# A change to a kernel

A Trainium2 kernel in raw Bass. Each change is traced through the code before it is run; then its result is given, and at the end why.

## The inputs

From the reference program:

~~~python
kernel_name = 'mk_xattn_ffn_d2_seqx_r8_2a8dde'
~~~

The reference program's inputs, by name, type and shape:

~~~text
x: float32 [2, 512, 128]
ctx_1024: float32 [2, 154, 128]
mask_BxS2_bk0: bool [2, 154]
L0_xattn_Wq: float32 [128, 128]
L0_xattn_bq: float32 [128]
L0_xattn_Wk: float32 [128, 128]
L0_xattn_bk: float32 [128]
L0_xattn_Wv: float32 [128, 128]
L0_xattn_bv: float32 [128]
L0_xattn_Wo: float32 [128, 128]
L0_xattn_bo: float32 [128]
L0_xattn_gamma: float32 [128]
L0_xattn_beta: float32 [128]
L0_ffn_wf: float32 [128, 128]
L0_ffn_uf: float32 [128, 128]
L0_ffn_bf: float32 [128]
L0_ffn_wi: float32 [128, 128]
L0_ffn_ui: float32 [128, 128]
L0_ffn_bi: float32 [128]
L0_ffn_wc: float32 [128, 128]
L0_ffn_uc: float32 [128, 128]
L0_ffn_bc: float32 [128]
L0_ffn_wo: float32 [128, 128]
L0_ffn_uo: float32 [128, 128]
L0_ffn_bo: float32 [128]
L0_ffn_in_c: float32 [128]
L1_xattn_Wq: float32 [128, 128]
L1_xattn_bq: float32 [128]
L1_xattn_Wkv: float32 [128, 256]
L1_xattn_bkv: float32 [256]
L1_xattn_Wo: float32 [128, 128]
L1_xattn_bo: float32 [128]
L1_ffn_Wg: float32 [128, 8]
L1_ffn_bg: float32 [8]
L1_ffn_W1: float32 [8, 128, 256]
L1_ffn_b1: float32 [8, 256]
L1_ffn_W2: float32 [8, 256, 128]
L1_ffn_b2: float32 [8, 128]
~~~

## The kernel

This version passes the check below. Parts that the changes do not touch are left out, as marked.

~~~python
from contextlib import ExitStack
import concourse.bass as bass
from concourse import mybir
P = 128
NB = 2
NJ = 4
T = NJ * P
TK = 154
KB = 32
TKP = P + KB
KR = TK - P
H = 16
HD = P // H
HG = 4
HQ = H // HG
GW = 32
E = 8
HC = 2
EPS_LN = 1e-5
EPS_DEN = 1e-6
MASKED = -1.75 * 2.0 ** 127
QK_SCALE = float(HD) ** -0.5
QB = HG * HD
ROW_ONE = 3 * QB
# ... lines 25 to 30 stand in the diff
U8 = mybir.dt.uint8
U32 = mybir.dt.uint32
ALU = mybir.AluOpType
ACT = mybir.ActivationFunctionType
AX = mybir.AxisListType
W_FFN = ("wf", "wi", "wc", "uf", "ui", "uc", "wo", "uo")
C_BQ0, C_BF, C_BI, C_BC, C_INC, C_BOF, C_BK1, C_BQ1, C_B1 = 0, 1, 2, 3, 4, 5, 6, 7, 8
N_COLS = C_B1 + E * HC
R_BO0, R_GAMMA, R_BETA, R_BO1, R_BG = 0, P, 2 * P, 3 * P, 4 * P
R_BK0, R_BV0, R_BV1 = R_BG + E, R_BG + E + P, R_BG + E + 2 * P
N_ROWS = R_BV1 + P
LN_X, LN_R, LN_X1, LN_X2, LN_X3 = range(5)
N_LN = 5
NJ_DVE = 2
# ... lines 45 to 55 left out
def two_blocks(nc, x, ctxt, mask, w_ctx, w_l0, w_ffn, w_l1, cols, rows, w1, w2, b2, out):
    with ExitStack() as ctx:
        def sb(name, shape, dt=F32):
            return ctx.enter_context(nc.sbuf_tensor(name, shape, dt))
        bank = [ctx.enter_context(nc.psum_tensor(f"bank{i}", [P, 512], F32)) for i in range(8)]
        def sem(name):
            return ctx.enter_context(nc.semaphore(name))
        x_t = sb("x_t", [P, NB, NJ, P])
        ctx_t = sb("ctx_t", [P, NB, TKP])
        ctx_rep = sb("ctx_rep", [P, NB, HG, KB])
        mask_u = sb("mask_u", [1, NB, TKP], U8)
        wc_s = sb("wc_s", [P, 4 * P])
        w0_s = sb("w0_s", [P, 2 * P])
        wf_s = sb("wf_s", [P, 8 * P])
        w3_s = sb("w3_s", [P, 2 * P + E])
        col = sb("col", [P, N_COLS])
# ... lines 72 to 77 left out
        w2_l = sb("w2_l", [P, E, HC, P], F32R)
        b1_t = sb("b1_t", [E * HC, P])
        b2_s = sb("b2_s", [3 * E, P])
# ... lines 81 to 91 stand in the diff
        iota_f = sb("iota_f", [P, E])
        bq0_1 = sb("bq0_1", [P, 1])
# ... lines 94 to 111 left out
        a_n = sb("a_n", [P, NB, NJ, P])
# ... lines 113 to 133 left out
        x2 = x_t
        x2_bo = x_beta
        s_n = a_n
        s_f = a_f
        q1 = q_m
        q_r1 = q_e
        NH = 2 * HC
        NEC = 3
        pair = sb("pair", [P, 2 * (NH + NEC), T], F32R)
        hid_h, hid_l = pair[:, 0:NH], pair[:, NH:2 * NH]
        ec_h, ec_l = pair[:, 2 * NH:2 * NH + NEC], pair[:, 2 * NH + NEC:]
        keys = pair[:, 0:12].rearrange("p (b n) t -> p b (n t)", b=NB)
        kz = keys[:, :, 0:H * TKP].rearrange("p b (q g k) -> p b q g k", q=HQ, g=HG)
# ... lines 147 to 157 stand in the diff
        nmax = sb("nmax", [P, NB, HQ, NJ, HG])
        nm_r1 = sb("nm_r1", [P, NB, HQ, NJ, HG])
# ... lines 160 to 187 left out
        ld_ctx = sem("ld_ctx")
        ld_row = sem("ld_row")
        ld_col = sem("ld_col")
        ld_mask = sem("ld_mask")
        ld_b2 = sem("ld_b2")
        ld_w0 = sem("ld_w0")
        ld_wf = sem("ld_wf")
        ld_w3 = sem("ld_w3")
        ld_w1 = sem("ld_w1")
        w1_based = sem("w1_based")
        ld_b1 = sem("ld_b1")
        b1_ready = sem("b1_ready")
        ld_w2 = sem("ld_w2")
        pool_step = sem("pool_step")
        consts_ready = sem("consts_ready")
        dve_step = sem("dve_step")
        eps_ready = sem("eps_ready")
        a_bo_ready = sem("a_bo_ready")
        r_ready = sem("r_ready")
# ... lines 207 to 219 stand in the diff
        pad_ready = sem("pad_ready")
        mask_pad = sem("mask_pad")
        ctx_rep_ready = sem("ctx_rep_ready")
        var_ready = sem("var_ready")
        mean_ready = sem("mean_ready")
        rstd_ready = sem("rstd_ready")
# ... lines 226 to 232 stand in the diff
        k0_ready = sem("k0_ready")
        v0_ready = sem("v0_ready")
        v1_ready = sem("v1_ready")
# ... lines 236 to 240 left out
        a_ready_act = sem("a_ready_act")
# ... lines 242 to 258 left out
        cell_ready = sem("cell_ready")
# ... lines 260 to 264 left out
        s_ready = sem("s_ready")
# ... lines 266 to 274 stand in the diff
        nm_tr = sem("nm_tr")
        nm_f_ready = sem("nm_f_ready")
# ... lines 277 to 286 left out
        x2_bo_ready = sem("x2_bo_ready")
# ... lines 288 to 318 left out
        ST = (0, 1, 6)
# ... lines 320 to 338 stand in the diff
            return min(len(ITEMS), ALONE + a * sum(PER_UNIT) + sum(PER_UNIT[:i]))
# ... lines 340 to 349 left out
        def item_bank(kind, m):
            return bank[ITEM_BANK[ITEMS.index((kind, m))]]
        def spread_bank(n):
            return XP[1][1] if n < 2 or n >= E else XP[0][1]
        def pv_done(u):
            return u // (HG + 1) * 2 + (2 if u % (HG + 1) == HG else 1)
        block = ctx.enter_context(nc.Block())
        @block.sync
# ... lines 358 to 363 stand in the diff
            sp.dma_start(w3_s[:], w_l1).then_inc(ld_w3, 16)
            for p in range(3):
                sp.dma_start(b2_s[p * E:(p + 1) * E], b2).then_inc(ld_b2, 16)
            sp.dma_start(w1_s[:], w1.rearrange("e d h -> d e h")).then_inc(ld_w1, 16)
            sp.dma_start(w1_first[:], w1[:, 0, :].partition_broadcast(P)).then_inc(ld_w1, 16)
            sp.dma_start(w2_s[:], w2.rearrange("e (c p) d -> p e c d", p=P)).then_inc(ld_w2, 16)
            sp.wait_ge(w1_based, 4)
            sp.wait_ge(b1_ready, 1)
            sp.dma_start(w1_s[0:1].rearrange("q e (c p) -> q (e c) p", c=HC), b1_t[:]).then_inc(ld_b1, 16)
            for k, (b, tiles, _) in enumerate(OUT):
                sp.wait_ge(res_ready, k + 1)
                sp.dma_start(out[b].rearrange("(p j) d -> p j d", j=NJ)[:, tiles], res[:, b, tiles]).then_inc(stored, 16)
            sp.wait_ge(stored, 16 * len(OUT))
        @block.gpsimd
        def _(pool):
            steps = [0]
            def link(ins):
                steps[0] += 1
                ins.then_inc(pool_step, 1)
                pool.wait_ge(pool_step, steps[0])
# ... lines 384 to 388 left out
            pool.iota(iota_u[:], pattern=[[1, E]], base=0, channel_multiplier=0).then_inc(consts_ready, 1)
            pool.wait_ge(consts_ready, 3)
# ... lines 391 to 398 left out
            def weight_lo(k):
                pool.wait_ge(w_hi, k + 1)
                w, h, lo = (w2_s, w2_h, w2_l) if k < 4 else (w1_s, w1_h, w1_l)
                s = slice(2 * (k % 4), 2 * (k % 4) + 2)
                pool.tensor_tensor(lo[:, s], w[:, s], h[:, s].bitcast(F32), ALU.subtract).then_inc(w_lo, 1)
# ... lines 404 to 429 stand in the diff
                add_rows(y_t, a_n, R_BO0, b, a_bo_ready)
            pool.wait_ge(ld_w1, 32)
# ... lines 432 to 445 stand in the diff
                                        bv[:, 0].rearrange("p (h d) -> p h d", d=HD), ALU.add))
                for g in range(HG):
                    q = slice(KB * g, KB * g + KB)
                    whole = v1[q, b, 1].rearrange("p (q g d) -> p q g d", g=HG, d=HD)[:, :, g]
# ... lines 450 to 482 stand in the diff
                                   ALU.subtract).then_inc(ec_lo, 1)
            def one_row(b):
# ... lines 485 to 497 left out
        def _(act):
# ... lines 499 to 502 left out
            def copy_out(src, dst, ready, n, done):
                act.wait_ge(ready, n)
                nc.scalar.activation(dst, src, ACT.Copy).then_inc(done, 1)
            def weight_hi(k):
                act.wait_ge(ld_w2 if k < 4 else ld_b1, 16)
                w, h = (w2_s, w2_h) if k < 4 else (w1_s, w1_h)
                s = slice(2 * (k % 4), 2 * (k % 4) + 2)
                nc.scalar.activation(h[:, s], w[:, s], ACT.Copy).then_inc(w_hi, 1)
# ... lines 511 to 514 left out
            def normalise(n, b, src, dst, ready, first=NJ_DVE):
                act.wait_ge(mean_rstd_ready, n * NB + b + 1)
                for j in range(first, NJ):
                    last = nc.scalar.activation(dst[:, b, j], src(b, j), ACT.Identity,
                                                bias=mean_rstd[:, n, b, j:j + 1], scale=rstd[:, n, b, j:j + 1])
                last.then_inc(ready, 1)
# ... lines 521 to 523 left out
            def query_exp(b):
                act.wait_ge(q0_mm, b + 1)
                if b == 0:
                    act.wait_ge(bq0_ready, 1)
# ... lines 528 to 530 left out
                nc.scalar.activation(q_e[:, b], q_m[:, b], ACT.Exp, scale=-1.0).then_inc(q0_exp, 1)
            def denominator(b):
                act.wait_ge(kv0_ready, b + 1)
                act.wait_ge(q0_ready, b + 1)
                nc.scalar.activation(den[:, b], q0[:, b], ACT.Identity, bias=eps_den[:],
# ... lines 536 to 546 stand in the diff
            denominator(0)
            query_exp(1)
            values_out(0)
            values_out(1)
# ... lines 551 to 571 stand in the diff
                    copy_out(bank[6][:], z_f[:, 0], z_tr, 1, z_f_ready)
            for step in range(NB):
                bias = gate0 if step == 0 else gate1
                for g in range(3):
                    if step == 0 and g == 2:
                        copy_out(bank[7][:], z_f[:, 1], z_tr, 2, z_f_ready)
# ... lines 578 to 596 stand in the diff
                copy_out(src, q_s[ROW_ONE:ROWS_ALL, b, q], nm_tr, m + 1, nm_f_ready)
            def item(i):
# ... lines 599 to 606 stand in the diff
                act.wait_ge(st_mm, u + 1)
# ... lines 608 to 610 left out
            def group_out(m):
                b, hq = divmod(m, HQ)
                act.wait_ge(pv_mm, pv_done(b * UPB + hq * (HG + 1) + HG))
                nc.scalar.activation(o_ev[b][hq], bank[PV][:], ACT.Copy).then_inc(o_ev_ready, 1)
# ... lines 615 to 628 left out
            def scaled_hi(n):
                act.wait_ge(ec_ready, n + 1)
                nc.scalar.activation(ec_h[:, n % NEC], ec[:, n % NEC], ACT.Copy).then_inc(ec_hi, 1)
            def hidden(n, c):
                g = n * HC + c
                act.wait_ge(h1_mm, g + 1)
                if g >= NH:
                    act.wait_ge(y_mm, (g - NH) // HC + 1)
                nc.scalar.activation(hid_h[:, g % NH], bank[RING[g % 4]][:], ACT.Relu).then_inc(hid_hi, 1)
            for b in range(NB):
# ... lines 639 to 652 stand in the diff
                    group_out(m)
# ... lines 654 to 674 left out
        def _(pe):
# ... lines 676 to 679 left out
            pe.wait_ge(ld_ctx, 32)
# ... lines 681 to 688 left out
            pe.wait_ge(consts_ready, 3)
            for b in range(NB):
                pe.wait_ge(a_ready, b + 1)
# ... lines 692 to 699 stand in the diff
                pe.wait_ge(k0_ready, b + 1)
# ... lines 701 to 706 stand in the diff
            def numerator(b):
# ... lines 708 to 710 left out
            def project(b):
                pe.wait_ge(u_ready, b + 1)
                for j in range(NJ):
# ... lines 714 to 743 stand in the diff
                    mm = pe.matmul(bank[3 * step + g][:], wf_s[:, g * P:(g + 1) * P], z_f[:, step],
                                   start=True, stop=step == 0)
# ... lines 746 to 752 stand in the diff
            for b in range(NB):
                pe.wait_ge(gates_act, b + 1)
                pe.matmul(bank[b][:], wf_s[:, 6 * P:7 * P], z_f[:, b], start=True, stop=False)
            pe.wait_ge(cell_ready, 1)
# ... lines 757 to 760 left out
            pe.wait_ge(cell_ready, 2)
# ... lines 762 to 769 left out
            pe.wait_ge(ld_w3, 16)
            def turn_in(b):
# ... lines 772 to 788 stand in the diff
                          q_s[0:ROWS_SCORE, b, q, j * P:(j + 1) * P], kz[0:ROWS_SCORE, b, q, g:g + 2, 0:TK],
                          start=True, stop=True).then_inc(score_mm, 1)
            def max_turn(m):
                b, q = divmod(m, HQ)
                pe.wait_ge(nm_parts, m + 1)
                to = item_bank("max", m)[ROW_ONE:ROWS_ALL, 0:T // 2].bitcast(BF16)
                for j in range(NJ):
                    last = pe.transpose(to[:, j * P:(j + 1) * P], nm_part[:, b, q, j], ident_b[:])
# ... lines 797 to 808 stand in the diff
                pe.wait_ge(nm_f_ready, b * HQ + hq + 1)
# ... lines 810 to 812 left out
                pe.matmul(bank[ST[u % 3]][:], stack, q_s[0:ROWS_ALL, b, hq], start=True, stop=True).then_inc(st_mm, 1)
# ... lines 814 to 874 left out
            def comb_spread(n):
# ... lines 876 to 881 stand in the diff
                pe.matmul(bank[spread_bank(n)][:], pick_e[:, e], comb_f[:, b], start=True, stop=True)\
# ... lines 883 to 949 left out
        def _(dve):
            steps = [0]
            def link(ins):
                steps[0] += 1
                ins.then_inc(dve_step, 1)
                dve.wait_ge(dve_step, steps[0])
            def ln_stats(n, b, src):
# ... lines 957 to 962 left out
                dve.tensor_scalar(vare[:, n, b], mv[:, n, b, :, 1], EPS_LN, None, ALU.add).then_inc(var_ready, 1)
                dve.tensor_scalar(neg_mean[:, n, b], mv[:, n, b, :, 0], -1.0, None, ALU.mult).then_inc(mean_ready, 1)
# ... lines 965 to 972 left out
                return ap.rearrange("p (j d) -> p j d", j=NJ)
# ... lines 974 to 982 stand in the diff
            dve.wait_ge(ld_ctx, 32)
            for g in range(HG):
                last = dve.tensor_copy(ctx_rep[:, :, g], ctx_t[:, :, P:TKP])
            last.then_inc(ctx_rep_ready, 1)
# ... lines 987 to 992 stand in the diff
            dve.memset(v_a[:, :, :, HD:HD + 1], 1.0)
# ... lines 994 to 1004 stand in the diff
                dve.tensor_tensor(k0_b[:, b, 0], bank[b][:, 0:P], row[:, R_BK0:R_BK0 + P], ALU.add)
# ... lines 1006 to 1009 left out
                dve.tensor_tensor(v0[:, b, 1, 0:P], bank[2 + b][:, P:2 * P], row[:, R_BV0:R_BV0 + P],
                                  ALU.add).then_inc(v0_ready, 1)
            def keys_phi(b):
                dve.wait_ge(k0_exp, b + 1)
                dve.scalar_tensor_tensor(out=k0[:, b], in0=k0_b[:, b], scalar=1.0, in1=k0_e[:, b],
                                         op0=ALU.add, op1=ALU.max).then_inc(k0_ready, 1)
# ... lines 1016 to 1018 left out
            def queries_phi(b):
                dve.wait_ge(q0_exp, b + 1)
                dve.scalar_tensor_tensor(out=q0[:, b], in0=bank[6 + b][:], scalar=bq0_1[:], in1=q_e[:, b],
                                         op0=ALU.add, op1=ALU.max).then_inc(q0_ready, 1)
# ... lines 1023 to 1025 left out
            def quotient(b):
                dve.wait_ge(rden_ready, b + 1)
                dve.wait_ge(num_mm, b + 1)
                dve.tensor_tensor(u_f[:, b], bank[6 + b][:], rden[:, b], ALU.mult).then_inc(u_ready, 1)
            for b in range(NB):
                ln_apply(LN_X, b, x_t, a_n, NJ_DVE).then_inc(a_ready, 1)
# ... lines 1032 to 1037 stand in the diff
            reciprocal(0)
            state(1)
# ... lines 1040 to 1043 left out
            def residual(b):
                dve.wait_ge(att0_mm, b + 1)
                dve.wait_ge(a_bo_ready, b + 1)
                dve.tensor_tensor(y_t[:, b], by_tile(bank[4 + b][:]), y_t[:, b], ALU.add).then_inc(r_ready, 1)
                dve.wait_ge(r_ready, b + 1)
# ... lines 1049 to 1051 left out
            dve.tensor_tensor(gate0[:, 2:3], bank[1][:, 2:3], col[:, C_BC:C_BC + 1], ALU.add)
            dve.tensor_scalar(gate0[:, 0:1], bank[1][:, 0:1], col[:, C_BF:C_BF + 1], 0.5, ALU.add, ALU.mult)
# ... lines 1054 to 1062 stand in the diff
            for j in range(NJ):
                last = dve.scalar_tensor_tensor(out=r_t[:, 0, j], in0=y_t[:, 0, j],
# ... lines 1065 to 1077 left out
            dve.wait_ge(x_beta_ready, 2)
            link(dve.tensor_tensor(x1[:, 1], r_t[:, 1], x_beta[:, 1], ALU.add))
# ... lines 1080 to 1093 stand in the diff
                    dve.tensor_scalar(g_f[:, 0], g_act[:, 0, 0], 1.0, c0_half[:], ALU.add, ALU.mult)
                else:
                    dve.scalar_tensor_tensor(out=g_f[:, 1], in0=g_act[:, 1, 0], scalar=1.0, in1=cell[:, 0],
                                             op0=ALU.add, op1=ALU.mult)
                dve.wait_ge(gates_act, 3 * step + 3)
                link(dve.scalar_tensor_tensor(out=g_i[:, step], in0=g_act[:, step, 1], scalar=1.0,
                                              in1=g_act[:, step, 2], op0=ALU.add, op1=ALU.mult))
                dve.scalar_tensor_tensor(out=cell[:, step], in0=g_i[:, step], scalar=0.5 if step == 0 else 1.0,
                                         in1=g_f[:, step], op0=ALU.mult, op1=ALU.add).then_inc(cell_ready, 1)
                dve.wait_ge(cell_ready, step + 1)
            for b in range(NB):
                dve.wait_ge(h_tr, b + 1)
                dve.tensor_tensor(x2[:, b], by_tile(bank[6 + b][:]), x1[:, b], ALU.add).then_inc(x2_ready, 1)
                dve.wait_ge(x2_ready, b + 1)
# ... lines 1108 to 1120 stand in the diff
                b, q = divmod(m, HQ)
                j, g = i // 2, i % 2 * 2
                dve.wait_ge(score_mm, n + 1)
                dve.tensor_reduce(nmax[:, b, q, j, g:g + 2],
                                  item_bank("score", n)[:, 0:2 * TK].rearrange("p (h k) -> p h k", k=TK),
                                  AX.X, ALU.max, negate=True).then_inc(max_taken, 1)
                if i == SPM - 1:
                    whole, rest = nmax[:, b, q], nm_r1[:, b, q]
                    part = [nm_part[:, b, q, :, HG * (1 + k):HG * (2 + k)] for k in range(3)]
                    dve.wait_ge(max_taken, n + 1)
# ... lines 1131 to 1133 left out
                    dve.tensor_tensor(part[2], rest, part[1], ALU.subtract).then_inc(nm_parts, 1)
            def tail(b, piece):
# ... lines 1136 to 1171 left out
                elif piece == T_PICK:
# ... lines 1173 to 1190 left out
                    dve.tensor_tensor(comb_part[:, b, :, 2], comb_r[:, b], comb_part[:, b, :, 1],
                                      ALU.subtract).then_inc(comb_ready, 1)
            def scaled(n):
# ... lines 1194 to 1196 left out
                if n >= NEC:
                    dve.wait_ge(h1_mm, (n - NEC + 1) * HC)
                dve.tensor_tensor(ec[:, n % NEC], bank[spread_bank(n)][:], e_f[:, b], ALU.mult).then_inc(ec_ready, 1)
# ... lines 1200 to 1204 left out
            def finish(k):
                b, tiles, to = OUT[k]
# ... lines 1207 to 1220 stand in the diff
                if u in (UNITS_ALL, UNITS_ALL + 2):
                    scaled((u - UNITS_ALL) // 2)
# ... lines 1223 to 1238 left out
def kernel(**inputs):
# ... lines 1240 to 1266 left out
    for name, v in laid.items():
        v = np.ascontiguousarray(v)
        arrays[f"in_{name}"] = v
        args.append(nc.dram_tensor(f"in_{name}", v.shape, mybir.dt.from_np(v.dtype), kind="ExternalInput").ap())
    args.append(nc.dram_tensor("out_x", (NB, T, P), F32, kind="ExternalOutput").ap())
# ... lines 1272 to 1274 left out
~~~

## The check

Each version is built for the chip and then run in the instruction-level simulator with its race detector on. The run must end, and the outputs must be finite and agree with the reference within bounds. A version can fail by a data race, a semaphore race, a deadlock, NaN or inf, wrong values, a read of memory that it has not written, or a refusal by the build. The simulator fills memory that was never written with NaN and refuses most reads of bytes that still belong to an earlier tile.

## Change 1, to the kernel above

~~~diff
--- before.py
+++ after.py
@@ -25,6 +25,10 @@
 ROWS_SCORE = ROW_ONE + 1
 NMW = 4 * HG
 ROWS_ALL = ROW_ONE + NMW
+SEL_K = ((0, ROW_ONE), (2 * QB, ROW_ONE))
+SEL_Q = ((4 * QB, ROWS_SCORE), (3 * QB, ROW_ONE))
+SEL_ON = (0, 1, 4, 6)
+SEL_W = 7 * QB + 1
 F32 = mybir.dt.float32
 F32R = mybir.dt.float32r
 BF16 = mybir.dt.bfloat16
@@ -81,11 +85,12 @@
         b2_r = sb("b2_r", [3 * E, P])
         b2_part = sb("b2_part", [3 * E, 3, P], BF16)
         pick_e = sb("pick_e", [3 * E, E, P], BF16)
+        hot = sb("hot", [3 * E, E])
         ident = sb("ident", [P, P])
         ident_b = sb("ident_b", [P, P], BF16)
         head_of = sb("head_of", [P, HG])
-        bias_q = sb("bias_q", [ROWS_SCORE, HQ])
-        bias_k = sb("bias_k", [ROW_ONE, HQ])
+        one_row = sb("one_row", [ROWS_SCORE, 1])
+        bk1_q = sb("bk1_q", [P, 1])
         exp_warm = sb("exp_warm", [1, 1])
         m_half = sb("m_half", [P, NJ])
         iota_u = sb("iota_u", [P, E], U32)
@@ -147,11 +152,12 @@
         kz_t = keys[:, :, H * TKP:H * TKP + HQ * P].rearrange("p b (q g k) -> p b q g k", q=HQ, g=HG)
         w1_first = prob[:, NB * 3:].rearrange("p n t -> p (n t)").rearrange("p (e h) -> p e h", e=E)
         q_s = sb("q_s", [P, NB, HQ, T], F32R)
-        wq_r = sb("wq_r", [P, HQ, ROWS_SCORE])
-        wk_r = sb("wk_r", [P, HQ, ROW_ONE])
-        ident_r = sb("ident_r", [P, HQ, ROW_ONE])
-        k_f = q_s[:, 1].rearrange("p q t -> p (q t)")[:, 0:NB * HQ * TKP]\
-            .rearrange("p (b q k) -> p b q k", b=NB, q=HQ)
+        q_late = sb("q_late", [P, 2, T], F32R)
+        q_hl = (pair[:, 12:14], q_late)
+        sel = sb("sel", [P, HQ, SEL_W], F32R)
+        k_hl = q_late[:, :, 0:NB * TKP]
+        k_flat = q_s[:, 1].rearrange("p q t -> p (q t)")[:, 0:NB * HQ * TKP]
+        k_f = k_flat.rearrange("p (q b k) -> p b q k", q=HQ, b=NB)
         v1 = k0_m
         v_a = sb("v_a", [P, NB, H, GW])
         v_b = sb("v_b", [P, NB, HQ, HG * GW])
@@ -207,13 +213,17 @@
         bq0_ready = sem("bq0_ready")
         v_pad = sem("v_pad")
         v_ready = sem("v_ready")
+        wk_scaled = sem("wk_scaled")
+        sel_zero = sem("sel_zero")
+        sel_ready = sem("sel_ready")
+        k_hi = sem("k_hi")
+        k_lo = sem("k_lo")
+        k_ones = sem("k_ones")
         kf_ready = sem("kf_ready")
-        k_ones = sem("k_ones")
-        k_lo = sem("k_lo")
         kz_ready = sem("kz_ready")
         head_ready = sem("head_ready")
-        blocks_ready = sem("blocks_ready")
-        bias_ready = sem("bias_ready")
+        hot_ready = sem("hot_ready")
+        pick_ready = sem("pick_ready")
         den_ready = sem("den_ready")
         rden_ready = sem("rden_ready")
         b2_ready = sem("b2_ready")
@@ -226,7 +236,7 @@
         mean_rstd_ready = sem("mean_rstd_ready")
         ctx_a_mm = sem("ctx_a_mm")
         ctx_b_mm = sem("ctx_b_mm")
-        b1_tr = sem("b1_tr")
+        k1_mm = sem("k1_mm")
         k_mm = sem("k_mm")
         k0_neg = sem("k0_neg")
         k0_exp = sem("k0_exp")
@@ -266,9 +276,11 @@
         s_ready_act = sem("s_ready_act")
         s_tr = sem("s_tr")
         s_f_ready = sem("s_f_ready")
-        q_mm = sem("q_mm")
+        q1_mm = sem("q1_mm")
         q_hi = sem("q_hi")
         q_lo = sem("q_lo")
+        q_mm = sem("q_mm")
+        q_ready = sem("q_ready")
         score_mm = sem("score_mm")
         max_taken = sem("max_taken")
         nm_parts = sem("nm_parts")
@@ -320,19 +332,23 @@
         PV = 4
         TB = (2, 3)
         XP = ((4, 5), (2, 3))
-        K_BANK = (3, 7, 4, 5)
+        K_BANK = (0, 2, 3)
+        K_PAIRS = [range(3 * k, min(3 * k + 3, HQ * NB)) for k in range(3)]
         OUT = ((0, slice(0, NJ), XP[0][1]), (1, slice(0, NJ // 2), XP[1][1]), (1, slice(NJ // 2, NJ), XP[0][0]))
         NM = NB * HQ
         SPM = 2 * NJ
-        ITEMS = [("turn", 0), ("query", 0), ("turn", 1), ("query", 1)] + [("score", n) for n in range(SPM)]
+        ITEMS = [("turn", 0), ("proj", 0), ("turn", 1), ("proj", 1), ("query", 0), ("query", 1)]
+        ITEMS += [("score", n) for n in range(SPM)] + [("query", 2), ("max", 0)]
         for m in range(1, NM):
             part = [("score", m * SPM + n) for n in range(SPM)]
-            if m + 1 < NM:
-                part.insert(0 if m == 1 else 4, ("query", m + 1))
-            part.insert(1 if m == 1 else 2, ("max", m - 1))
+            if m + 2 < NM:
+                part.append(("query", m + 2))
+            if m > 1:
+                part.insert(4, ("max", m - 1))
             ITEMS += part
         ITEMS.append(("max", NM - 1))
-        ALONE = ITEMS.index(("max", 0)) + 4
+        FIRST = 6
+        ALONE = ITEMS.index(("max", 0)) + 6
         PER_UNIT = (3, 2, 2, 2, 2)
         def items_upto(u):
             a, i = divmod(u + 1, HG + 1)
@@ -358,6 +374,7 @@
         def _(sp):
             for b in range(NB):
                 sp.dma_start(x_t[:, b], x[b].rearrange("(p j) d -> p j d", j=NJ)).then_inc(ld_x[b], 16)
+            sp.wait_ge(ld_ctx, 32)
             sp.dma_start(row[:], rows.partition_broadcast(P)).then_inc(ld_row, 16)
             sp.dma_start(w0_s[:], w_l0).then_inc(ld_w0, 16)
             sp.dma_start(wf_s[:], w_ffn).then_inc(ld_wf, 16)
@@ -404,26 +421,22 @@
             def add_rows(dst, src, off, b, done):
                 v = row[:, off:off + P].rearrange("p (o d) -> p o d", o=1).broadcast_to([P, NJ, P])
                 pool.tensor_tensor(dst[:, b], src[:, b], v, ALU.add).then_inc(done, 1)
-            def three_blocks(dst, w, scale):
-                for k in range(3):
-                    pool.tensor_scalar(dst[:, :, QB * k:QB * k + QB].rearrange("p q (d g) -> p q d g", g=HG),
-                                       w.rearrange("p (d q g) -> p q d g", q=HQ, g=HG), scale, None, ALU.mult)\
-                        .then_inc(blocks_ready, 1)
-            three_blocks(ident_r, ident[:], 1.0)
-            pool.wait_ge(blocks_ready, 3)
+            pool.wait_ge(sel_zero, 1)
+            for k in SEL_ON:
+                pool.tensor_copy(sel[:, :, QB * k:QB * k + QB].rearrange("p q (d g) -> p q d g", g=HG),
+                                 ident[:].rearrange("p (d q g) -> p q d g", q=HQ, g=HG)).then_inc(sel_ready, 1)
+            link(pool.tensor_tensor(hot[:], ident[0:3 * E, 0:E], ident[0:3 * E, E:2 * E], ALU.add))
+            pool.tensor_tensor(hot[:], hot[:], ident[0:3 * E, 2 * E:3 * E], ALU.add).then_inc(hot_ready, 1)
+            pool.wait_ge(hot_ready, 1)
+            pool.wait_ge(sel_ready, len(SEL_ON))
             pool.memset(k_f[ROW_ONE:ROWS_ALL].bitcast(F32), 1.0).then_inc(k_ones, 1)
             pool.wait_ge(k_ones, 1)
             for b in range(NB):
                 rstd_of(LN_X, b)
-            pool.wait_ge(ld_ctx, 32)
-            three_blocks(wk_r, wc_s[:, 3 * P:4 * P], QK_SCALE)
             pool.wait_ge(ld_row, 16)
             for b in range(NB):
                 pool.wait_ge(ld_x[b], 16)
                 add_rows(x_beta, x_t, R_BETA, b, x_beta_ready)
-            pool.memset(wq_r[:, :, ROW_ONE:ROW_ONE + 1], 0.0)
-            pool.wait_ge(ld_w3, 16)
-            three_blocks(wq_r, w3_s[:, 0:P], 1.0)
             for b in range(NB):
                 pool.wait_ge(a_ready, b + 1)
                 pool.wait_ge(a_ready_act, b + 1)
@@ -432,14 +445,19 @@
             for k in range(4):
                 s = slice(2 * k, 2 * k + 2)
                 pool.tensor_tensor(w1_s[:, s], w1_s[:, s], w1_first[:, s], ALU.subtract).then_inc(w1_based, 1)
-            for k in range(2):
-                weight_lo(k)
+            pool.wait_ge(w1_based, 4)
+            pool.wait_ge(ld_b2, 48)
+            link(pool.tensor_copy(b2_part[:, 0], b2_s[:]))
+            link(pool.tensor_tensor(b2_r[:], b2_s[:], b2_part[:, 0], ALU.subtract))
+            link(pool.tensor_copy(b2_part[:, 1], b2_r[:]))
+            pool.tensor_tensor(b2_part[:, 2], b2_r[:], b2_part[:, 1], ALU.subtract).then_inc(b2_ready, 1)
+            pool.wait_ge(b2_ready, 1)
             for b in range(NB):
                 rstd_of(LN_R, b)
             for b in range(NB):
                 rstd_of(LN_X1, b)
             pool.wait_ge(v_pad, 1)
-            def second_values(b):
+            for b in range(NB):
                 pool.wait_ge(v1_ready, b + 1)
                 bv = row[:, R_BV1:R_BV1 + P].rearrange("p (o d) -> p o d", o=1).broadcast_to([P, 2, P])
                 link(pool.tensor_tensor(v_a[:, b, :, 0:HD], v1[:, b, 0].rearrange("p (h d) -> p h d", d=HD),
@@ -450,33 +468,21 @@
                     link(pool.tensor_tensor(v_b[q, b, :, GW * g:GW * g + HD], whole,
                                             bv[q, 1].rearrange("p (q g d) -> p q g d", g=HG, d=HD)[:, :, g],
                                             ALU.add))
-            second_values(0)
-            pool.wait_ge(kf_ready, HQ + 1)
-            pool.wait_ge(k_lo, HQ)
-            pool.wait_ge(head_ready, 1)
-            for g in range(HG):
-                pool.tensor_scalar(kz[0:ROWS_ALL, :, :, g], k_f[0:ROWS_ALL], head_of[0:ROWS_ALL, g:g + 1],
-                                   1.0, ALU.mult, ALU.mult).then_inc(kz_ready, 1)
-                pool.tensor_scalar(kz_t[0:ROWS_ALL, :, :, g], k_f[0:ROWS_ALL, :, :, P:TKP],
-                                   head_of[0:ROWS_ALL, g:g + 1], 1.0, ALU.mult, ALU.mult).then_inc(kz_ready, 1)
-            second_values(1)
             pool.memset(v_done[:], 0.0).then_inc(v_ready, 1)
+            pool.wait_ge(v_ready, 1)
+            pool.wait_ge(cell_ready, 1)
+            weight_lo(0)
+            weight_lo(1)
+            pool.wait_ge(cell_ready, 2)
+            weight_lo(2)
             for b in range(NB):
                 rstd_of(LN_X2, b)
-            for b in range(NB):
-                add_rows(x2_bo, x2, R_BO1, b, x2_bo_ready)
-            def rows_of(k):
-                return ident[0:3 * E, k * E:(k + 1) * E].rearrange("p (e o) -> p e o", o=1)\
-                    .broadcast_to([3 * E, E, P])
-            link(pool.tensor_tensor(pick_e[:], rows_of(0), rows_of(1), ALU.add))
-            link(pool.tensor_tensor(pick_e[:], pick_e[:], rows_of(2), ALU.add))
-            pool.wait_ge(ld_b2, 48)
-            link(pool.tensor_copy(b2_part[:, 0], b2_s[:]))
-            link(pool.tensor_tensor(b2_r[:], b2_s[:], b2_part[:, 0], ALU.subtract))
-            link(pool.tensor_copy(b2_part[:, 1], b2_r[:]))
-            pool.tensor_tensor(b2_part[:, 2], b2_r[:], b2_part[:, 1], ALU.subtract).then_inc(b2_ready, 1)
-            for k in range(2, 8):
-                weight_lo(k)
+            for m in range(6):
+                pool.wait_ge(nm_parts, m + 1)
+                if m < 5:
+                    weight_lo(3 + m)
+                if m in (1, 5):
+                    add_rows(x2_bo, x2, R_BO1, m // 4, x2_bo_ready)
             def scaled_lo(n):
                 pool.wait_ge(ec_hi, n + 1)
                 pool.tensor_tensor(ec_l[:, n % NEC], ec[:, n % NEC], ec_h[:, n % NEC].bitcast(F32),
@@ -536,11 +542,26 @@
                                      scale=kv0[:, b, P:P + 1]).then_inc(den_ready, 1)
             act.wait_ge(eps_ready, 1)
             nc.scalar.activation(exp_warm[:], eps_den[0:1, :], ACT.Exp)
-            for b in range(NB):
-                normalise(LN_X, b, lambda b, j: x_t[:, b, j], a_n, a_ready_act)
+            act.wait_ge(hot_ready, 1)
+            nc.scalar.activation(pick_e[:], hot[:].rearrange("p (e o) -> p e o", o=1).broadcast_to([3 * E, E, P]),
+                                 ACT.Copy).then_inc(pick_ready, 1)
+            normalise(LN_X, 0, lambda b, j: x_t[:, b, j], a_n, a_ready_act)
+            act.wait_ge(ld_ctx, 32)
+            wk = wc_s[:, 3 * P:4 * P]
+            nc.scalar.activation(wk, wk, ACT.Copy, scale=QK_SCALE).then_inc(wk_scaled, 1)
+            normalise(LN_X, 1, lambda b, j: x_t[:, b, j], a_n, a_ready_act)
+            act.wait_ge(ld_mask, 16)
+            act.wait_ge(mask_pad, 1)
+            act.wait_ge(k_ones, 1)
+            masked = mask_u[:].rearrange("o b (q k) -> o b q k", q=1).broadcast_to([1, NB, HQ, TKP])
+            nc.scalar.activation(k_f[ROW_ONE:ROWS_SCORE], masked, ACT.Copy, scale=MASKED).then_inc(kf_ready, 1)
             key_exp(0)
             copy_out(bank[6][:], a_f[:, 0], a_tr, 1, a_f_ready)
-            copy_out(bank[5][0:E * HC, T - P:T], b1_t[:], b1_tr, 1, b1_ready)
+            act.wait_ge(k1_mm, 1)
+            act.wait_ge(bq0_ready, 1)
+            nc.scalar.activation(k_hl[:, 0], bank[5][:, 0:NB * TKP], ACT.Identity, bias=bk1_q[:],
+                                 scale=1.0).then_inc(k_hi, 1)
+            copy_out(bank[5][0:E * HC, T - P:T], b1_t[:], k1_mm, 1, b1_ready)
             query_exp(0)
             key_exp(1)
             copy_out(bank[7][:], a_f[:, 1], a_tr, 2, a_f_ready)
@@ -551,21 +572,20 @@
             denominator(1)
             act.wait_ge(ld_wf, 16)
             nc.scalar.activation(uo_half[:], wf_s[:, 7 * P:8 * P], ACT.Copy, scale=0.5).then_inc(uo_ready, 1)
-            act.wait_ge(ld_mask, 16)
-            act.wait_ge(mask_pad, 1)
-            act.wait_ge(k_ones, 1)
-            masked = mask_u[:].rearrange("o b (q k) -> o b q k", q=1).broadcast_to([1, NB, HQ, TKP])
-            nc.scalar.activation(k_f[ROW_ONE:ROWS_SCORE], masked, ACT.Copy, scale=MASKED).then_inc(kf_ready, 1)
-            for k in range(8):
-                weight_hi(k)
+            for k, pairs in enumerate(K_PAIRS):
+                n = len(pairs) * TKP
+                copy_out(bank[K_BANK[k]][0:ROW_ONE, 0:n], k_flat[0:ROW_ONE, pairs[0] * TKP:pairs[0] * TKP + n],
+                         k_mm, k + 1, kf_ready)
+            act.wait_ge(head_ready, 1)
+            act.wait_ge(kf_ready, 1 + len(K_PAIRS))
+            for g in range(HG):
+                own = head_of[0:ROWS_ALL, g:g + 1]
+                nc.scalar.activation(kz[0:ROWS_ALL, :, :, g], k_f[0:ROWS_ALL], ACT.Copy, scale=own)\
+                  .then_inc(kz_ready, 1)
+                nc.scalar.activation(kz_t[0:ROWS_ALL, :, :, g], k_f[0:ROWS_ALL, :, :, P:TKP], ACT.Copy, scale=own)\
+                  .then_inc(kz_ready, 1)
             act.wait_ge(r_ready, 2)
             normalise(LN_R, 1, lambda b, j: y_t[:, b, j], y_t, y_ready, 0)
-            act.wait_ge(bias_ready, 1)
-            for q in range(HQ):
-                act.wait_ge(k_mm, q + 1)
-                src = bank[K_BANK[q]][0:ROW_ONE, 0:NB * TKP].rearrange("p (b k) -> p b k", b=NB)
-                nc.scalar.activation(k_f[0:ROW_ONE, :, q], src, ACT.Identity, bias=bias_k[:, q:q + 1],
-                                     scale=1.0).then_inc(kf_ready, 1)
             for b in range(NB):
                 normalise(LN_X1, b, lambda b, j: x1[:, b, j], z_n, z_ready_act)
                 if b == 0:
@@ -578,19 +598,28 @@
                     act.wait_ge(gates_mm, 3 * step + g + 1)
                     nc.scalar.activation(g_act[:, step, g], bank[3 * step + g][:], ACT.Tanh,
                                          bias=bias[:, g:g + 1], scale=1.0 if g == 2 else 0.5).then_inc(gates_act, 1)
+                if step == 0:
+                    for k in range(8):
+                        weight_hi(k)
             for b in range(NB):
                 act.wait_ge(h_mm, b + 1)
                 nc.scalar.activation(h_f[:, b], bank[b][:], ACT.Tanh, bias=col[:, C_BOF:C_BOF + 1],
                                      scale=1.0).then_inc(h_act, 1)
             def turn_out(b):
                 copy_out(item_bank("turn", b)[:], s_f[:, b], s_tr, b + 1, s_f_ready)
-            def query_hi(m):
+            def query_hi(b):
+                act.wait_ge(q1_mm, b + 1)
+                if b == 1:
+                    act.wait_ge(k_mm, len(K_PAIRS))
+                nc.scalar.activation(q_hl[b][:, 0], item_bank("proj", b)[:], ACT.Identity, bias=col[:, C_BQ1:C_BQ1 + 1],
+                                     scale=1.0).then_inc(q_hi, 1)
+            def query_out(m):
                 b, q = divmod(m, HQ)
                 act.wait_ge(q_mm, m + 1)
                 if b == 1:
                     act.wait_ge(kz_ready, 2 * HG)
                 nc.scalar.activation(q_s[0:ROWS_SCORE, b, q], item_bank("query", m)[0:ROWS_SCORE], ACT.Identity,
-                                     bias=bias_q[:, q:q + 1], scale=1.0).then_inc(q_hi, 1)
+                                     bias=one_row[:], scale=1.0).then_inc(q_ready, 1)
             def max_out(m):
                 b, q = divmod(m, HQ)
                 src = item_bank("max", m)[ROW_ONE:ROWS_ALL, 0:T // 2].bitcast(BF16)
@@ -599,8 +628,10 @@
                 kind, m = ITEMS[i]
                 if kind == "turn":
                     turn_out(m)
+                elif kind == "proj":
+                    query_hi(m)
                 elif kind == "query":
-                    query_hi(m)
+                    query_out(m)
                 elif kind == "max":
                     max_out(m)
             def exps(u):
@@ -639,14 +670,14 @@
                 normalise(LN_X2, b, lambda b, j: x2[:, b, j], s_n, s_ready_act)
                 if b == 0:
                     item(0)
-            for i in range(1, 4):
+            for i in range(1, FIRST):
                 item(i)
             for u in range(-1, UNITS_ALL + LAG + 1):
                 if 0 <= u < UNITS_ALL:
                     exps(u)
                 if u < UNITS_ALL:
                     for i in items_after(u):
-                        if i >= 4:
+                        if i >= FIRST:
                             item(i)
                 m, late = divmod(u - LAG - 1, HG + 1)
                 if late == HG and m >= 0:
@@ -692,8 +723,10 @@
                 pe.wait_ge(a_ready_act, b + 1)
                 transposes(bank[6 + b], a_n[:, b], a_tr)
                 if b == 0:
+                    pe.wait_ge(wk_scaled, 1)
+                    pe.matmul(bank[5][:, 0:NB * TKP], wc_s[:, 3 * P:4 * P], ctx_t[:], start=True, stop=True)
                     pe.wait_ge(ld_col, 16)
-                    pe.transpose(bank[5][0:E * HC, T - P:T], col[:, C_B1:C_B1 + E * HC], ident[:]).then_inc(b1_tr, 1)
+                    pe.transpose(bank[5][0:E * HC, T - P:T], col[:, C_B1:C_B1 + E * HC], ident[:]).then_inc(k1_mm, 1)
                 pe.wait_ge(ld_w0, 16)
                 pe.wait_ge(a_f_ready, b + 1)
                 pe.matmul(bank[6 + b][:], w0_s[:, 0:P], a_f[:, b], start=True, stop=True).then_inc(q0_mm, 1)
@@ -701,6 +734,7 @@
                 pe.wait_ge(v0_ready, b + 1)
                 if b == 1:
                     pe.wait_ge(b1_ready, 1)
+                    pe.wait_ge(k_lo, 1)
                 o = bank[4 + b][:, 0:P + 1]
                 pe.matmul(o, k0[:, b, 0], v0[:, b, 0], start=True, stop=False)
                 pe.matmul(o, k0[0:KR, b, 1], v0[0:KR, b, 1], start=False, stop=True).then_inc(kv0_mm, 1)
@@ -714,30 +748,33 @@
                     last = pe.matmul(bank[4 + b][:, j * P:(j + 1) * P], u_f[:, b, j * P:(j + 1) * P],
                                      w0_s[:, P:2 * P], start=True, stop=True)
                 last.then_inc(att0_mm, 1)
+            def select(out, windows, q, parts):
+                for k, (at, n) in enumerate(windows):
+                    mm = pe.matmul(out[0:n], sel[:, q, at:at + n], parts[:, k], start=k == 0, stop=k == 1)
+                return mm
             numerator(0)
+            pe.wait_ge(v1_ready, NB)
+            pe.wait_ge(sel_ready, len(SEL_ON))
+            for k, pairs in enumerate(K_PAIRS):
+                for i in pairs:
+                    q, b = divmod(i, NB)
+                    c = i % 3 * TKP
+                    last = select(bank[K_BANK[k]][:, c:c + TKP], SEL_K, q, k_hl[:, :, b * TKP:b * TKP + TKP])
+                last.then_inc(k_mm, 1)
             numerator(1)
             project(0)
-            pe.wait_ge(v1_ready, NB)
             pe.wait_ge(ld_wf, 16)
             pe.wait_ge(ld_col, 16)
             for g in range(3):
-                pe.matmul(bank[1][:, g:g + 1], wf_s[:, (3 + g) * P:(4 + g) * P], col[:, C_INC:C_INC + 1],
-                          start=True, stop=True)
-            pe.wait_ge(blocks_ready, 9)
-            for q in range(HQ):
-                last = pe.matmul(bank[1][0:ROW_ONE, 8 + 2 * q:10 + 2 * q], ident_r[:, q], col[:, C_BK1:C_BK1 + 2],
+                last = pe.matmul(bank[1][:, g:g + 1], wf_s[:, (3 + g) * P:(4 + g) * P], col[:, C_INC:C_INC + 1],
                                  start=True, stop=True)
             last.then_inc(gate_c_mm, 1)
             project(1)
-            for q in range(HQ):
-                if q >= 2:
-                    pe.wait_ge(r_ready, q - 1)
-                pe.matmul(bank[K_BANK[q]][0:ROW_ONE, 0:NB * TKP], wk_r[:, q], ctx_t[:], start=True, stop=True)\
-                  .then_inc(k_mm, 1)
             pe.wait_ge(gate_c_ready, 1)
             pe.wait_ge(z_ready, 1)
             pe.wait_ge(z_ready_act, 1)
             transposes(bank[6], z_n[:, 0], z_tr)
+            pe.wait_ge(kf_ready, 1 + len(K_PAIRS))
             for step in range(NB):
                 pe.wait_ge(z_f_ready, step + 1)
                 for g in range(3):
@@ -746,7 +783,6 @@
                     if step == 0:
                         mm.then_inc(gates_mm, 1)
                         if g == 1:
-                            pe.wait_ge(k_lo, HQ)
                             pe.wait_ge(z_ready, 2)
                             pe.wait_ge(z_ready_act, 2)
                             transposes(bank[7], z_n[:, 1], z_tr)
@@ -772,17 +808,19 @@
                 pe.wait_ge(s_ready, b + 1)
                 pe.wait_ge(s_ready_act, b + 1)
                 transposes(item_bank("turn", b), s_n[:, b], s_tr)
+            def project_q(b):
+                pe.wait_ge(s_f_ready, b + 1)
+                pe.matmul(item_bank("proj", b)[:], w3_s[:, 0:P], s_f[:, b], start=True, stop=True).then_inc(q1_mm, 1)
             def query(m):
                 b, q = divmod(m, HQ)
-                pe.wait_ge(s_f_ready, b + 1)
-                pe.matmul(item_bank("query", m)[0:ROWS_SCORE], wq_r[:, q], s_f[:, b], start=True, stop=True)\
-                  .then_inc(q_mm, 1)
+                pe.wait_ge(q_lo, b + 1)
+                select(item_bank("query", m)[:], SEL_Q, q, q_hl[b]).then_inc(q_mm, 1)
             def scores(n):
                 m, i = divmod(n, SPM)
                 b, q = divmod(m, HQ)
                 j, g = i // 2, i % 2 * 2
                 if i == 0:
-                    pe.wait_ge(q_lo, m + 1)
+                    pe.wait_ge(q_ready, m + 1)
                 if n == 0:
                     pe.wait_ge(kz_ready, 2 * HG)
                 pe.matmul(item_bank("score", n)[:, 0:2 * TK].rearrange("p (g k) -> p g k", k=TK),
@@ -797,12 +835,13 @@
                 last.then_inc(nm_tr, 1)
             def wait_item(i):
                 kind, m = ITEMS[i]
-                pe.wait_ge({"turn": s_f_ready, "query": q_lo, "score": max_taken, "max": nm_f_ready}[kind], m + 1)
+                pe.wait_ge({"turn": s_f_ready, "proj": q_lo, "query": q_ready, "score": max_taken,
+                            "max": nm_f_ready}[kind], m + 1)
             def item(i):
                 if BEFORE[i] is not None:
                     wait_item(BEFORE[i])
                 kind, m = ITEMS[i]
-                {"turn": turn_in, "query": query, "score": scores, "max": max_turn}[kind](m)
+                {"turn": turn_in, "proj": project_q, "query": query, "score": scores, "max": max_turn}[kind](m)
             def st(u):
                 b, n = divmod(u, UPB)
                 hq, i = UNITS[n]
@@ -876,6 +915,7 @@
                 b, e = divmod(n, E)
                 if e == 0:
                     pe.wait_ge(comb_f_ready, b + 1)
+                    pe.wait_ge(pick_ready, 1)
                 pe.wait_ge(*((ec_ready, n) if n else (o_normed, HQ + 2)))
                 if n == 2:
                     pe.wait_ge(o_ev_ready, NB * HQ)
@@ -974,9 +1014,15 @@
             dve.memset(ctx_t[:, :, TK:TKP], 0.0).then_inc(pad_ready, 1)
             dve.memset(eps_den[:], EPS_DEN).then_inc(eps_ready, 1)
             dve.memset(v0[:, :, :, P:P + 1], 1.0)
+            dve.memset(sel[:].bitcast(F32), 0.0).then_inc(sel_zero, 1)
+            dve.memset(one_row[:], 0.0)
             link(dve.memset(nm_part[:], 0.0))
             dve.memset(nm_part[:, :, :, :, 0:1], 1.0)
-            dve.memset(bias_q[ROW_ONE:ROWS_SCORE], 1.0)
+            dve.memset(one_row[ROW_ONE:ROWS_SCORE], 1.0)
+            dve.wait_ge(consts_ready, 3)
+            dve.tensor_copy(iota_f[:], iota_u[:])
+            link(dve.tensor_reduce(head_of[:], ident[:].rearrange("p (c g) -> p g c", g=HG), AX.X, ALU.add))
+            dve.memset(head_of[ROW_ONE:ROWS_SCORE], 1.0).then_inc(head_ready, 1)
             link(dve.memset(v_a[:], 0.0))
             dve.wait_ge(ld_x[0], 16)
             ln_stats(LN_X, 0, x_t[:, 0])
@@ -987,6 +1033,9 @@
             dve.wait_ge(ld_x[1], 16)
             ln_stats(LN_X, 1, x_t[:, 1])
             dve.wait_ge(ld_col, 16)
+            dve.wait_ge(ld_mask, 16)
+            dve.memset(mask_u[:, :, TK:TKP], 1).then_inc(mask_pad, 1)
+            dve.tensor_scalar(bk1_q[:], col[:, C_BK1:C_BK1 + 1], QK_SCALE, None, ALU.mult)
             dve.tensor_scalar(bq0_1[:], col[:, C_BQ0:C_BQ0 + 1], 1.0, None, ALU.add)
             dve.tensor_scalar(bq0_neg[:], col[:, C_BQ0:C_BQ0 + 1], -1.0, None, ALU.mult).then_inc(bq0_ready, 1)
             link(dve.memset(v_b[:], 0.0))
@@ -994,11 +1043,6 @@
             for g in range(HG):
                 last = dve.memset(v_b[KB * g:KB * g + KB, :, :, GW * g + HD:GW * g + HD + 1], 1.0)
             last.then_inc(v_pad, 1)
-            dve.wait_ge(ld_mask, 16)
-            dve.memset(mask_u[:, :, TK:TKP], 1).then_inc(mask_pad, 1)
-            dve.wait_ge(consts_ready, 3)
-            link(dve.tensor_reduce(head_of[:], ident[:].rearrange("p (c g) -> p g c", g=HG), AX.X, ALU.add))
-            dve.memset(head_of[ROW_ONE:ROWS_SCORE], 1.0).then_inc(head_ready, 1)
             dve.wait_ge(ld_row, 16)
             def keys_values(b):
                 dve.wait_ge(ctx_a_mm, b + 1)
@@ -1032,6 +1076,9 @@
             keys_values(0)
             keys_phi(0)
             keys_values(1)
+            dve.wait_ge(k_hi, 1)
+            dve.scalar_tensor_tensor(out=k_hl[:, 1], in0=bank[5][:, 0:NB * TKP], scalar=bk1_q[:],
+                                     in1=k_hl[:, 0].bitcast(F32), op0=ALU.add, op1=ALU.subtract).then_inc(k_lo, 1)
             queries_phi(0)
             state(0)
             keys_phi(1)
@@ -1054,9 +1101,6 @@
             dve.tensor_scalar(gate0[:, 1:2], bank[1][:, 1:2], col[:, C_BI:C_BI + 1], 0.5, ALU.add, ALU.mult)
             dve.tensor_scalar(gate1[:, 0:2], col[:, C_BF:C_BF + 2], 0.5, None, ALU.mult)
             dve.tensor_copy(gate1[:, 2:3], col[:, C_BC:C_BC + 1])
-            turned = bank[1][0:ROW_ONE, 8:8 + 2 * HQ].rearrange("p (q c) -> p q c", c=2)
-            dve.tensor_scalar(bias_k[:], turned[:, :, 0], QK_SCALE, None, ALU.mult)
-            dve.tensor_copy(bias_q[0:ROW_ONE], turned[:, :, 1]).then_inc(bias_ready, 1)
             dve.tensor_scalar(c0_half[:], col[:, C_INC:C_INC + 1], 0.5, None, ALU.mult).then_inc(gate_c_ready, 1)
             residual(1)
             gamma = row[:, R_GAMMA:R_GAMMA + P].rearrange("p (o d) -> p o d", o=1).broadcast_to([P, NJ, P])
@@ -1080,14 +1124,6 @@
             ln_stats(LN_X1, 1, x1[:, 1])
             for b in range(NB):
                 ln_apply(LN_X1, b, x1, z_n, NJ_DVE).then_inc(z_ready, 1)
-            dve.wait_ge(bias_ready, 1)
-            for q in range(HQ):
-                rows = slice(2 * QB, 3 * QB)
-                dve.wait_ge(kf_ready, q + 2)
-                src = bank[K_BANK[q]][rows, 0:NB * TKP].rearrange("p (b k) -> p b k", b=NB)
-                dve.scalar_tensor_tensor(out=k_f[rows, :, q], in0=src, scalar=bias_k[rows, q:q + 1],
-                                         in1=k_f[rows, :, q].bitcast(F32), op0=ALU.add, op1=ALU.subtract)\
-                   .then_inc(k_lo, 1)
             for step in range(NB):
                 dve.wait_ge(gates_act, 3 * step + 1)
                 if step == 0:
@@ -1108,13 +1144,10 @@
                 ln_stats(LN_X2, b, x2[:, b])
             for b in range(NB):
                 ln_apply(LN_X2, b, x2, s_n, NJ_DVE).then_inc(s_ready, 1)
-            def query_lo(m):
-                b, q = divmod(m, HQ)
-                rows = slice(QB, 2 * QB)
-                dve.wait_ge(q_hi, m + 1)
-                dve.scalar_tensor_tensor(out=q_s[rows, b, q], in0=item_bank("query", m)[rows],
-                                         scalar=bias_q[rows, q:q + 1],
-                                         in1=q_s[rows, b, q].bitcast(F32), op0=ALU.add, op1=ALU.subtract)\
+            def query_lo(b):
+                dve.wait_ge(q_hi, b + 1)
+                dve.scalar_tensor_tensor(out=q_hl[b][:, 1], in0=item_bank("proj", b)[:], scalar=col[:, C_BQ1:C_BQ1 + 1],
+                                         in1=q_hl[b][:, 0].bitcast(F32), op0=ALU.add, op1=ALU.subtract)\
                    .then_inc(q_lo, 1)
             def maximum(n):
                 m, i = divmod(n, SPM)
@@ -1207,14 +1240,13 @@
                 dve.wait_ge(y_tr, k + 1)
                 dve.tensor_tensor(res[:, b, tiles], by_tile(bank[to][:])[:, tiles], x3[:, b, tiles], ALU.add)\
                    .then_inc(res_ready, 1)
-            dve.tensor_copy(iota_f[:], iota_u[:])
             for u in range(-1, UNITS_ALL + LAG):
                 if u < UNITS_ALL:
                     for i in items_after(u):
                         kind, m = ITEMS[i]
                         if kind == "score":
                             maximum(m)
-                        elif kind == "query":
+                        elif kind == "proj":
                             query_lo(m)
                 if u - UPB in UNIT_DVE:
                     tail(*UNIT_DVE[u - UPB])
~~~

### Trace

1. Hunks in order.
- Constants: `SEL_K`, `SEL_Q`, `SEL_ON`, `SEL_W` = 225.
- Buffers: `hot`, `one_row`, `bk1_q`, `sel`, `q_late` new; `q_hl`, `k_hl`, `k_flat` are views; `k_f` becomes (q b k).
- Semaphores: `wk_scaled`, `sel_zero`, `sel_ready`, `k_hi`, `hot_ready`, `pick_ready`, `k1_mm`, `q1_mm`, `q_ready` new.
- `K_BANK` = (0, 2, 3), `K_PAIRS`, `ITEMS` with "proj", `FIRST`, `ALONE`.
- SP: waits `ld_ctx` 32.
- Pool: fills `sel`, `hot`; `b2_part` earlier; `kz` removed; `weight_lo` and `x2_bo` moved.
- ACT: `pick_e`, in-place scale of `wk`, mask, `k_hl[:, 0]` from bank 5, `k_flat` copies, `kz`, `weight_hi` moved, `query_hi`, `query_out`.
- PE: key matmul into bank 5, `select`, `project_q`, waits on `k_lo`, `kf_ready`, `pick_ready`.
- DVE: memsets, `head_of` and mask pad moved, `bk1_q`, `k_hl[:, 1]` from bank 5, `query_lo` per batch.

2. Do the selectors give the old row layout? QB = 32, ROW_ONE = 96, blocks 0, 1, 4, 6 hold the permutation. `SEL_K`: columns 0:96 are blocks on, on, off, applied to hi; columns 64:160 are off, off, on, applied to lo. Keys become hi, hi, lo, as with the old `rows = slice(2 * QB, 3 * QB)`. `SEL_Q`: columns 128:225 are on, off, on and one zero column; columns 96:192 are off, on, off. Queries become hi, lo, hi; row 96 is 0 plus `one_row` = 1. The first window has `start=True` and covers every row the second touches. Values agree.

3. Key packing. `K_PAIRS` = 0..2, 3..5, 6..7. i = 0: q 0, b 0, bank 0, column 0. i = 4: q 2, b 0, bank 2, column 160. i = 7: q 3, b 1, bank 3, columns 160:320. The widest span is 480 of 512. `k_flat` offset i·160 equals (q·2 + b)·160, matching "(q b k)". Each group closes before the next `start=True`, which clears bits and leaves data.

4. Bank 5, writes. PE writes columns 0:320 by matmul after `wk_scaled`, then columns 384:512 of partitions 0:16 by the transpose, which carries `k1_mm`. Matmuls complete in program order, so `k1_mm` 1 covers both. The earlier PE lines 681 to 688 are left out. The overwrite at b = 1 waits `b1_ready` 1 and `k_lo` 1, so both readers have finished by then.

5. Bank 5, reads. ACT issues
`nc.scalar.activation(k_hl[:, 0], bank[5][:, 0:NB * TKP], ...).then_inc(k_hi, 1)`
and directly after it
`copy_out(bank[5][0:E * HC, T - P:T], b1_t[:], k1_mm, 1, b1_ready)`,
whose only wait, `k1_mm` 1, is already met. DVE runs `dve.wait_ge(k_hi, 1)` and then reads `in0=bank[5][:, 0:NB * TKP]` on all 128 partitions. Is the ACT copy ordered against the DVE read? `k_hi` fires before the copy, so it releases DVE just as ACT moves to the copy. The printed DVE waits ahead of it are `k0_exp` 1 (from `key_exp(0)`, earlier on ACT than both reads), `ctx_a_mm` and `k_hi`. None follows the copy; DVE has no printed wait on `b1_ready`, and ACT none on `k_lo`. Lines 1006 to 1009 are left out, are untouched by the diff, and end `keys_values`. The two reads share bank 5 and quadrant 0 (partitions 0:16 against 0:128), at disjoint columns. The Trainium skill, "PSUM — Partial Sum Buffer", states that two engines on one bank and quadrant collide, ScalarE read with VectorE read included, and at disjoint columns too. Before the change the copy was the only printed reader of bank 5 here. Finding: an unordered bank conflict.

6. New names, first writer. `sel`: DVE memset, `sel_zero`, four Pool copies into disjoint blocks, PE waits `sel_ready` 4. `hot`: linked, then `hot_ready`; `pick_e` reaches PE by `pick_ready`. `one_row`: the zero memset is separated from the row 96 memset by `link(dve.memset(nm_part[:], 0.0))`; partition 96 starts a quadrant. The Pool `def one_row(b)` is local to the Pool function and does not shadow the tensor for ACT or DVE. `bk1_q`: written ahead of `bq0_ready` on the FIFO DVE queue; ACT waits `bq0_ready` 1, and the DVE read lies behind `link(dve.memset(v_b[:], 0.0))`. All are written before use.

7. Aliases. `k_hl` lies in `q_late`, which `query_hi(1)` overwrites after `k_mm` 3; the lo half follows `q_hi` 2. `k_f` lies in `q_s[:, 1]`; `query_out` waits `kz_ready` 8, and ACT gives 2 × 4 = 8. `q_hl[0]` is rows 12:14 of the 14 rows of `pair`, beyond `keys` (2560 + 512 = 3072 = 6 × 512 per batch). Those rows are also `ec_l`, written after `ec_hi`, which trails PE's `comb_spread`, far behind queries 0 to 3. Closed.

8. Banks 0, 2, 3. PE waits `v1_ready` 2, `k0_ready` and `v0_ready` before the selects; which banks `values_out` reads is left out. `kf_ready` counts 1 (mask) + 3, all from ACT, and PE waits for 4 before the gate matmuls reuse these banks. The removed `k_lo` HQ wait guarded the old key banks 3, 7, 4 and 5, of which `K_BANK` keeps only bank 3, covered by the `kf_ready` wait; the removed `r_ready` waits guarded banks 4 and 5, which `K_BANK` no longer holds.

9. Deadlock? SP's `ld_ctx` wait depends on loads that no printed SP line issues; their issuer is left out. ACT waits `hot_ready`, Pool waits `sel_zero`, which DVE gives with no wait ahead. `weight_hi(4..7)` needs `ld_b1`, hence `w1_based` 4 and `b1_ready`, both earlier than the gates. `weight_lo(0)` needs `w_hi` 1, issued after step 0. ("max", 0) has index 15, `ALONE` = 21. ("max", 1) is at 29 against `items_upto(4)` = 32; ("max", 4) at 59 against 65; ("max", 7) at 83 of 84 items, reached by u = 34. Pool's last `nm_parts` wait, for 6, needs item 63, reached at u = 19, ahead of the tail if `UPB` is 20; that definition is left out. No cycle appears in the printed lines.

10. Legality and space. Pool touches no PSUM. Each DVE `scalar_tensor_tensor` that the change adds or rewrites has one PSUM input, and its SBUF operands start at partition 0. On a float32r stationary operand 97 columns wide the Trainium skill does not say. SBUF gains 4096 + 3600 bytes and loses 1552 + 2 × 1536, about 3 KiB net; the total cannot be formed.

11. Weighing. Values, counts and initial writes close. At least one fault stands on the printed lines: the ACT copy into `b1_t` and the DVE `k_lo` instruction both read bank 5, quadrant 0, with no semaphore between them. It comes early, before the selects. No build refusal follows from a printed line. The remaining doubt is whether the detector reports a read against a read. The forecast is a PSUM bank conflict reported as a data race.

Verdict before the run: it fails with a data race (chance of passing: 27 in 100).

### Result

The version failed with a data race.

~~~text
PsumBankConflict: PSUM bank conflict (core 0): DVE READ(bank5) and the earlier Activation READ(bank5) both use PSUM bank 5, partitions 0-31, and nothing orders them: the earlier instruction is Activation instruction #16 and engine DVE is only synchronized with Activation instructions through #15.
Prior Instruction I-292 : ACT Activation wait:S[k1_mm]>=1 out=[dt.float32@b1_t_set:[[128, 16], [1, 128]]] in=[dt.float32@bank5_set+384:[[512, 16], [1, 128]], 0, 1, 0] func=ActivationFunctionType.Copy  update:S[b1_ready]++1
Current Instruction I-1768 : DVE TensorScalarPtr wait:S[k_hi]>=1 out=[dt.float32r@q_late_set+512:[[1024, 128], [1, 320]]] in=[dt.float32@bank5_set:[[512, 128], [1, 320]], dt.float32@bk1_q_set:[[1, 128], [1, 1]], dt.float32@q_late_set:[[1024, 128], [1, 320]]] op0=AluOpType.add reverse0=False op1=AluOpType.subtract reverse1=False apply_transpose=False is_tensor_scalar_addr=False is_scalar_tensor_tensor=True is_tensor_tensor_scan=False negate_second_output=False  update:S[k_lo]++1
~~~

## Why change 1 failed

Another version passed the same check. Against the failing version:

~~~diff
--- before.py
+++ after.py
@@ -26,9 +26,9 @@
 NMW = 4 * HG
 ROWS_ALL = ROW_ONE + NMW
 SEL_K = ((0, ROW_ONE), (2 * QB, ROW_ONE))
-SEL_Q = ((4 * QB, ROWS_SCORE), (3 * QB, ROW_ONE))
+SEL_Q = ((4 * QB, ROWS_SCORE), (5 * QB, ROWS_SCORE))
 SEL_ON = (0, 1, 4, 6)
-SEL_W = 7 * QB + 1
+SEL_W = 8 * QB + 1
 F32 = mybir.dt.float32
 F32R = mybir.dt.float32r
 BF16 = mybir.dt.bfloat16
@@ -561,9 +561,10 @@
             act.wait_ge(bq0_ready, 1)
             nc.scalar.activation(k_hl[:, 0], bank[5][:, 0:NB * TKP], ACT.Identity, bias=bk1_q[:],
                                  scale=1.0).then_inc(k_hi, 1)
-            copy_out(bank[5][0:E * HC, T - P:T], b1_t[:], k1_mm, 1, b1_ready)
             query_exp(0)
             key_exp(1)
+            act.wait_ge(k_lo, 1)
+            copy_out(bank[5][0:E * HC, T - P:T], b1_t[:], k1_mm, 1, b1_ready)
             copy_out(bank[7][:], a_f[:, 1], a_tr, 2, a_f_ready)
             denominator(0)
             query_exp(1)
~~~

After change 1 two engines read `bank[5]`. ACT writes `k_hl[:, 0]` with `.then_inc(k_hi, 1)` and then issues `copy_out(bank[5][0:E * HC, T - P:T], b1_t[:], k1_mm, 1, b1_ready)`. This copy is I-292: 16 partitions, columns 384:512, and its wait on `k1_mm` is already met. DVE passes `dve.wait_ge(k_hi, 1)` and reads `bank[5][:, 0:NB * TKP]` in I-1768: 128 partitions, columns 0:320.

`k_hi` orders DVE only behind ACT instruction #15, and the copy is #16. Both reads use partitions 0-31 of one bank.

The rule is in the message and in the Trainium skill, "PSUM — Partial Sum Buffer": two engines may not use one bank and 32-partition quadrant at once, even read against read and at disjoint columns.

The kernel before the change had the same copy. It was safe there because the DVE instruction reading `bank[5][:, 0:NB * TKP]` did not exist.

The repair moves the copy behind `key_exp(1)` and puts `act.wait_ge(k_lo, 1)` ahead of it. `k_lo` fires when the DVE read completes, so this is a cure. PE still waits on `b1_ready` and `k_lo` before it overwrites the bank. The passing version also changes `SEL_Q` and `SEL_W`: the second query window becomes columns 160:257, again off, on, off, now 97 wide, and `SEL_W` becomes 257. These lines touch neither of the two reads that the message names; whether they are needed to pass was not run separately.

On a chip (not run), that page says overlapping reads raise `PSUM_COLLISION` and mostly return wrong data.

The trace in hindsight. Step 5 decided it and named the pair that the message reports. Two sentences there are false. The first is "The printed DVE waits ahead of it are `k0_exp` 1 … `ctx_a_mm` and `k_hi`". Also printed ahead are `consts_ready`, `ld_x`, `ld_ctx`, `ld_col`, `ld_mask` and `ld_row`, and the `dve_step` waits of `link`; none follows the copy, so the finding holds. The second says that lines 1006 to 1009 "end `keys_values`". They lie inside it; the function ends with the printed `dve.tensor_tensor` that increments `v0_ready`. The counts of steps 2, 3, 7, 9 and 10 recompute.

The result settles that the detector reports read against read, that no left-out DVE wait orders the pair, and that the build accepts the 97-column operand. Steps 4, 5, 8 and 9 rested partly on left-out lines. "Values agree" in step 2 is not run for this version.

To carry over. When a change adds a reader of a PSUM bank on a second engine, list every access that the first engine makes to that bank and quadrant after the increment that releases the new reader. Each one must be ordered against the new reader, for example by one wait ahead of the first of them, even for reads at disjoint columns.
